# A change to a kernel

A Trainium2 kernel in Tile for eight cores. Each change is traced through the code before it is run; then its result is given, and at the end why.

## The inputs

From the reference program:

~~~python
kernel_name = 'mk_adj_preln_d2_adj_128_656e69'
~~~

The reference program's inputs, by name, type and shape, before any split over the cores:

~~~text
x: bfloat16 [16, 1024, 128]
adj: bfloat16 [16, 1024, 1024]
nodemask: bfloat16 [16, 1024]
L0_gnn_weight: bfloat16 [4, 128, 128]
L0_gnn_w_ih: bfloat16 [4, 384, 128]
L0_gnn_w_hh: bfloat16 [4, 384, 128]
L0_gnn_b_ih: bfloat16 [4, 384]
L0_gnn_b_hh: bfloat16 [4, 384]
L1_gnn_W: bfloat16 [4, 128, 128]
L1_gnn_b: bfloat16 [4, 128]
L1_gnn_gamma: bfloat16 [4, 128]
L1_gnn_beta: bfloat16 [4, 128]
~~~

## The kernel

This version passes the check below.

~~~python
from concourse import mybir
from concourse.libnrt import (
    PhysicalAddress,
    get_dma_mask_from_physical,
    logical_to_physical_core_id,
)
BF = mybir.dt.bfloat16
F32 = mybir.dt.float32
ACT = mybir.ActivationFunctionType
ALU = mybir.AluOpType
EPS = 1e-5
NTOT = 16384.0
def input_shard_spec():
    c = ("core_a", "core_b", "hbm")
    return {"x": (c, None, None), "adj": (c, None, None), "nodemask": (c, None)}
def kernel(tc, ins, outs):
    nc = tc.nc
    out = outs[0]
    x, adj, nodemask = ins["x"], ins["adj"], ins["nodemask"]
    v, s_, pe, gp, sp = nc.vector, nc.scalar, nc.tensor, nc.gpsimd, nc.sync
    with (
        tc.sbuf_pool(name="const", bufs=1) as cp,
        tc.sbuf_pool(name="work", bufs=2) as wp,
        tc.sbuf_pool(name="state", bufs=4) as hp,
        tc.tile_pool(name="dram", bufs=1, space=mybir_dram()) as dp,
        tc.psum_pool(name="psA", bufs=2) as psA,
        tc.psum_pool(name="psG", bufs=1) as psG,
        tc.psum_pool(name="psT", bufs=2) as psT,
    ):
        E = mybir.EngineType
        xs = [cp.tile([128, 8, 128], BF, name=f"x{b}") for b in range(2)]
        xr = [cp.tile([128, 8, 128], BF, name=f"xr{b}") for b in range(2)]
        A = [cp.tile([128, 8, 1024], BF, name=f"A{b}") for b in range(2)]
        AT = [cp.tile([128, 8, 1024], BF, name=f"AT{b}") for b in range(2)]
        wn = [cp.tile([128, 3, 128], BF, name=f"wn{j}") for j in range(2)]
        w0n = cp.tile([128, 128], BF, name="w0n")
        rows = cp.tile([36, 128], BF, name="rows")
        wT = {nm: cp.tile([128, 4, 384], BF, name=f"{nm}T") for nm in ("w_ih", "w_hh")}
        W0T = cp.tile([128, 4, 128], BF, name="W0T")
        W1 = cp.tile([128, 4, 128], BF, name="W1")
        bbc = cp.tile([128, 384], BF, name="bbc")
        maskb = cp.tile([128, 2, 1024], BF, name="maskb")
        def load_x(b):
            for h in range(2):
                sp.dma_start(
                    out=xs[b][:, h * 4 : h * 4 + 4, :],
                    in_=x[b, h * 512 : (h + 1) * 512, :].rearrange("(p k) c -> p k c", k=4),
                )
        def load_A(b, hf, k):
            sp.dma_start(
                out=A[b][:, k : k + 4, hf * 512 : (hf + 1) * 512],
                in_=adj[b, k * 128 : (k + 4) * 128, hf * 512 : (hf + 1) * 512].rearrange("(p k) n -> p k n", k=4),
            )
        def load_AT(i):
            sp.dma_start(out=AT[i // 8][:, i % 8, :],
                         in_=adj[i // 8, :, (i % 8) * 128 : (i % 8 + 1) * 128], transpose=True)
        with tc.manual_schedule(engines={E.SP}):
            load_x(0)
            load_A(0, 0, 0)
            sp.dma_start(out=wn[0][:], in_=ins["L0_gnn_w_ih"][0].rearrange("(p g) d -> p g d", g=3))
            sp.dma_start(out=w0n[:], in_=ins["L0_gnn_weight"][0])
            load_A(0, 1, 0)
            load_A(0, 0, 4)
            sp.dma_start(out=wn[1][:], in_=ins["L0_gnn_w_hh"][0].rearrange("(p g) d -> p g d", g=3))
            load_x(1)
            load_A(0, 1, 4)
            for hf in range(2):
                for k in (0, 4):
                    load_A(1, hf, k)
        ident = cp.tile([128, 128], BF, name="ident")
        identf = cp.tile([128, 128], F32, name="identf")
        ones = cp.tile([128, 128], F32, name="ones")
        negsq = cp.tile([128, 128], F32, name="negsq")
        gp.memset(ones[:], 1.0)
        gp.affine_select(out=identf[:], in_=ones[:], compare_op=ALU.is_equal, fill=0.0, base=0,
                         pattern=[[-1, 128]], channel_multiplier=1)
        gp.dma_start(out=rows[0:12, :], in_=ins["L0_gnn_b_ih"][:, :].rearrange("l (g p) -> (l g) p", p=128))
        gp.dma_start(out=rows[12:24, :], in_=ins["L0_gnn_b_hh"][:, :].rearrange("l (g p) -> (l g) p", p=128))
        gp.dma_start(out=rows[24:28, :], in_=ins["L1_gnn_gamma"][:, :])
        gp.dma_start(out=rows[28:32, :], in_=ins["L1_gnn_beta"][:, :])
        gp.dma_start(out=rows[32:36, :], in_=ins["L1_gnn_b"][:, :])
        mhalf = cp.tile([128, 4], F32, name="mhalf")
        gp.memset(mhalf[:], -0.5)
        epsT = cp.tile([128, 1], F32, name="epsT")
        v.memset(epsT[:], EPS)
        dummy = cp.tile([128, 1], F32, name="dummy")
        dummy2 = cp.tile([128, 1], F32, name="dummy2")
        al = [cp.tile([128, 8, 14 if i == 3 else 8], F32, name=f"al{i}") for i in range(4)]
        gp.memset(al[3][:], 0.0)
        hNt = [[cp.tile([128, 8, 132], BF, name=f"hN{b}{j}") for j in range(2)] for b in range(2)]
        for b in range(2):
            for j in range(2):
                gp.memset(hNt[b][j][:, :, 128:129], 1.0)
        def gq(q):
            return A[q // 2][:].rearrange("p k n -> p (k n)")[:, (q % 2) * 3584 : (q % 2 + 1) * 3584].rearrange(
                "p (r e) -> p r e", r=7
            )
        class LN:
            def __init__(self, src, dst4, use_sqrt, ndve, late=False, ks=range(4)):
                self.late = late
                self.ks, self.sl = ks, slice(ks[0], ks[-1] + 1)
                self.src, self.dst, self.use_sqrt, self.nact = src, dst4, use_sqrt, 4 - ndve
                self.mv = wp.tile([128, 4, 2], F32, name="lnmv")
                self.st = wp.tile([128, 4, 6], F32, name="lnst")
                self.rs = wp.tile([128, 4], F32, name="lnrs")
                self.nm = wp.tile([128, 4], F32, name="lnnm")
            def bn(self, ks):
                for k in ks:
                    v.bn_stats(out=self.st[:, k, :], in_=self.src(k))
            def stats(self):
                self.bn(self.ks)
                self.aggr()
            def aggr(self):
                for k in self.ks:
                    v.bn_aggr(out=self.mv[:, k, :], in_=self.st[:, k, :])
                if not self.late:
                    self.stats2()
            def stats2(self):
                sl = self.sl
                if self.use_sqrt:
                    self.sd = wp.tile([128, 4], F32, name="lnsd")
                    s_.activation(self.sd[:, sl], self.mv[:, sl, 1], ACT.Sqrt, bias=epsT[:])
                else:
                    v.tensor_scalar(self.rs[:, sl], self.mv[:, sl, 1], EPS, None, ALU.add)
                    gp.tensor_tensor(self.rs[:, sl], self.rs[:, sl], mhalf[:, sl], ALU.pow)
            def scale(self):
                sl = self.sl
                if self.use_sqrt:
                    v.reciprocal(self.rs[:, sl], self.sd[:, sl])
                v.scalar_tensor_tensor(out=self.nm[:, sl], in0=self.mv[:, sl, 0], scalar=-1.0, in1=self.rs[:, sl],
                                       op0=ALU.mult, op1=ALU.mult)
            def apply(self, ks=None):
                rs, nm, na = self.rs, self.nm, self.nact
                for k in ks or self.ks:
                    if k < na:
                        s_.activation(self.dst[:, k, :], self.src(k), ACT.Relu, bias=nm[:, k : k + 1], scale=rs[:, k : k + 1])
                        continue
                    v.tensor_scalar(self.dst[:, k, :], self.src(k), rs[:, k : k + 1], nm[:, k : k + 1], ALU.mult, ALU.add)
                    if k % 2 == 1:
                        v.tensor_scalar(self.dst[:, k - 1 : k + 1, :], self.dst[:, k - 1 : k + 1, :], 0.0, None, ALU.max)
        def a_mm(p, lhs, rhs, hf, ks):
            for k in ks:
                pe.matmul(p[:], lhs[:, k, 0:128], rhs[:, k, hf * 512 : (hf + 1) * 512], start=(k == 0), stop=(k == 7))
        hT = [None, None]
        hNd = [None, None]
        cols = cp.tile([128, 36], F32, name="cols")
        brz = cp.tile([128, 12], F32, name="brz")
        nb = cp.tile([128, 384], BF, name="nb")
        weff = cp.tile([128, 4, 384], BF, name="weff")
        hz = [cp.tile([128, 1024], BF, name=f"hz{b}") for b in range(2)]
        nz = [cp.tile([128, 1024], BF, name=f"nz{b}") for b in range(2)]
        hmT = [cp.tile([128, 1024], BF, name=f"hmT{b}") for b in range(2)]
        hN = [hNt[0][0], hNt[1][0]]
        xT = cp.tile([128, 512], BF, name="xT")
        hzx = cp.tile([128, 512], BF, name="hzx")
        degc = cp.tile([128, 16], F32, name="degc")
        degb = cp.tile([128, 2048], F32, name="degb")
        def make_weff(l):
            p = psT.tile([128, 512], F32, name="pt")
            pe.matmul(p[:, 0:384], W0T[:, l, :], wT["w_ih"][:, l, :], start=True, stop=True)
            s_.copy(weff[:, l, :], p[:, 0:384])
        def input_ln(b, ndve):
            hNd[b] = hp.tile([128, 8, 128], BF, name=f"hNd{b}", bufs=2)
            return [LN(lambda k, h=h: xs[b][:, h * 4 + k, :], hNd[b][:, h * 4 : h * 4 + 4, :], b == 0, ndve[h])
                    for h in range(2)]
        def input_T(b, h, evac):
            p = psT.tile([128, 512], F32, name="pt")
            for kk in range(4):
                pe.matmul(p[:, kk * 128 : (kk + 1) * 128], hNd[b][:, h * 4 + kk, :], ident[:], start=True, stop=True)
            evac(hT[b][:, h * 512 : (h + 1) * 512], p[:])
        def weights0(j):
            nm = ("w_ih", "w_hh")[j]
            p = psG.tile([128, 512], F32, name=("pr", "pz")[j])
            for g in range(3):
                pe.matmul(p[:, g * 128 : (g + 1) * 128], wn[j][:, g, :], ident[:], start=True, stop=True)
            if j == 0:
                pe.matmul(p[:, 384:512], w0n[:], ident[:], start=True, stop=True)
                s_.copy(W0T[:, 0, :], p[:, 384:512])
            s_.copy(wT[nm][:, 0, :].rearrange("d (p g) -> d g p", g=3),
                    p[:, 0:384].rearrange("d (g p) -> d g p", g=3))
        def biases():
            if True:
                pc = psT.tile([128, 512], F32, name="pt")
                pe.matmul(pc[:, 0:36], rows[:], ident[0:36, 0:36], start=True, stop=True)
                s_.copy(cols[:], pc[:, 0:36])
                v.tensor_add(brz[:], cols[:, 0:12], cols[:, 12:24])
        def load_w(dst, nm):
            sp.dma_start(out=dst[:, 1:4, :].rearrange("d l g -> d (l g)"),
                         in_=ins[nm][1:4].rearrange("l g d -> (l g) d"), transpose=True)
        class Gate:
            def __init__(self, b, l, hf, mT, hnew, hNnew):
                self.b, self.l, self.hf, self.mT, self.hnew, self.hNnew = b, l, hf, mT, hnew, hNnew
                self.sl = slice(hf * 512, (hf + 1) * 512)
                self.h = hT[b]
            def mm(self, wi_first=False):
                self.wi_first = wi_first
                self.mm_a()
                self.mm_b()
            def mm_a(self):
                wi, wh = weff[:, self.l, :], wT["w_hh"][:, self.l, :]
                mT = self.mT
                hv = self.h[:, self.sl]
                if self.l == 3:
                    hv = hv.rearrange("c (k p) -> c p k", k=4)
                self.pr = psG.tile([128, 512], F32, name="pr")
                self.pz = psG.tile([128, 512], F32, name="pz")
                if self.hf == 1 and self.b == 1 and self.l == 3:
                    self.px = psA.tile([128, 512], F32, name="pa")
                    self.ph = psA.tile([128, 512], F32, name="pa")
                elif self.hf == 0:
                    self.px = psG.tile([128, 512], F32, name="px")
                    self.ph = psG.tile([128, 512], F32, name="ph")
                else:
                    self.px = psT.tile([128, 512], F32, name="pt")
                    self.ph = psT.tile([128, 512], F32, name="pt")
                if self.wi_first:
                    pe.matmul(self.pr[:], wi[:, 0:128], mT[:], start=True, stop=False)
                    pe.matmul(self.px[:], wi[:, 256:384], mT[:], start=True, stop=True)
                    pe.matmul(self.pr[:], wh[:, 0:128], hv, start=False, stop=True)
                    pe.matmul(self.ph[:], wh[:, 256:384], hv, start=True, stop=True)
                    self.hv = hv
                    return
                pe.matmul(self.pr[:], wh[:, 0:128], hv, start=True, stop=False)
                pe.matmul(self.pr[:], wi[:, 0:128], mT[:], start=False, stop=True)
                pe.matmul(self.ph[:], wh[:, 256:384], hv, start=True, stop=True)
                pe.matmul(self.px[:], wi[:, 256:384], mT[:], start=True, stop=True)
                self.hv = hv
            def mm_b(self):
                wi, wh = weff[:, self.l, :], wT["w_hh"][:, self.l, :]
                pe.matmul(self.pz[:], wh[:, 128:256], self.hv, start=True, stop=False)
                pe.matmul(self.pz[:], wi[:, 128:256], self.mT[:], start=False, stop=True)
            def r(self):
                l = self.l
                self.rt = wp.tile([128, 512], BF, name="r")
                s_.activation(self.rt[:], self.pr[:], ACT.Sigmoid, bias=brz[:, l * 3 : l * 3 + 1])
            def t(self, split=False):
                l = self.l
                self.tt = wp.tile([128, 512], F32, name="t")
                v.scalar_tensor_tensor(out=self.tt[:], in0=self.ph[:], scalar=cols[:, 12 + l * 3 + 2 : 12 + l * 3 + 3],
                                       in1=self.rt[:], op0=ALU.add, op1=ALU.mult)
                if not split:
                    self.t2()
            def t2(self):
                v.tensor_add(self.tt[:], self.tt[:], self.px[:])
            def z(self):
                l = self.l
                self.zt = wp.tile([128, 512], BF, name="z")
                s_.activation(self.zt[:], self.pz[:], ACT.Sigmoid, bias=brz[:, l * 3 + 1 : l * 3 + 2])
            def n(self):
                l = self.l
                self.nt = wp.tile([128, 512], BF, name="n")
                s_.activation(self.nt[:], self.tt[:], ACT.Tanh, bias=cols[:, l * 3 + 2 : l * 3 + 3])
            def blend(self):
                b, sl, n, hf = self.b, self.sl, self.nt, self.hf
                d = wp.tile([128, 512], BF, name="d")
                v.tensor_sub(d[:], self.h[:, sl], n[:])
                v.tensor_mul(d[:], self.zt[:], d[:])
                v.tensor_add(self.hnew[:, sl], n[:], d[:])
                sp.dma_start(out=self.hNnew[:, hf * 4 : hf * 4 + 4, :], in_=self.hnew[:, sl], transpose=True)
            def pre_zm(self, e):
                self.zm = wp.tile([128, 512], BF, name="zm")
                e.tensor_tensor(self.zm[:], self.zt[:], maskb[:, self.b, self.sl], ALU.mult)
            def pre_hz(self, e):
                nat = lambda t: t.rearrange("c (p k) -> c p k", k=4)
                e.tensor_tensor(nat(hz[self.b][:, self.sl]), self.h[:, self.sl].rearrange("c (k p) -> c p k", k=4),
                                nat(self.zm[:]), ALU.mult)
            def pre_cm(self, e):
                self.c = wp.tile([128, 512], BF, name="cm")
                e.tensor_tensor(self.c[:], maskb[:, self.b, self.sl], self.zm[:], ALU.subtract)
            def pre(self):
                self.pre_zm(v)
                self.pre_hz(gp)
                self.pre_cm(v)
            def post(self):
                v.tensor_mul(nz[self.b][:, self.sl], self.nt[:], self.c[:])
        def bnd_x(b, hf):
            p = psT.tile([128, 512], F32, name="pt")
            pe.matmul(p[:], ident[:], xr[b][:, hf * 4 : hf * 4 + 4, :].rearrange("p k c -> p (k c)"), start=True, stop=False)
            return p
        def bnd_T(b, hf, p=None, parts=(range(4),), mid=None):
            lead = (b, hf) == (0, 0)
            if lead:
                p = psT.tile([128, 512], F32, name="pt")
            else:
                p = p or bnd_x(b, hf)
            for src in (hzx if lead else hz[b], nz[b]):
                if src is nz[b] and mid is not None:
                    mid()
                for kk in range(4):
                    k = hf * 4 + kk
                    pe.matmul(p[:, kk * 128 : (kk + 1) * 128], src[:, k * 128 : (k + 1) * 128], ident[:],
                              start=(lead and src is hzx and kk == 0), stop=(src is nz[b] and kk == 3))
            r = [LN(lambda k: p[:, k * 128 : (k + 1) * 128], hN[b][:, hf * 4 : hf * 4 + 4, 0:128], b == 1,
                    4 if b == 0 and hf == 1 else 0, b == 1, ks) for ks in parts]
            return r if len(r) > 1 else r[0]
        def rowsum(i, on_act):
            b, k = i // 8, i % 8
            if on_act:
                junk = wp.tile([128, 1024], BF, name="junka")
                s_.activation(junk[:], A[b][:, k, :], ACT.Copy, scale=-1.0, accum_out=degc[:, i : i + 1])
            else:
                junk = wp.tile([128, 1024], BF, name="junk")
                v.tensor_scalar(junk[:], A[b][:, k, :], -1.0, 0.0, ALU.mult, ALU.add, accum_out=degc[:, i : i + 1])
        def deg_finish():
            degd = dp.tile([2048], F32, name="degd")
            sp.dma_start(out=degd[:].rearrange("(g p k) -> p g k", g=4, k=4), in_=degc[:].rearrange("p (g k) -> p g k", k=4))
            sp.dma_start(out=degb[:], in_=degd[:].partition_broadcast(128))
        def evac_m(hf, p, l=0):
            m = wp.tile([128, 512], BF, name=f"mT{hf}")
            if l == 3:
                s_.copy(m[:], p[:])
            else:
                s_.copy(m[:].rearrange("c (k p) -> c k p", k=4), p[:].rearrange("c (p k) -> c k p", k=4))
            return m
        def step(b, l, nsum, nAT, hooks={}, pas=None, m0=None):
            hook = lambda nm: hooks[nm]() if nm in hooks else None
            if pas is not None:
                a_mm(pas[1], hNd[b], A[b], 1, range(8))
            else:
                pas = [psA.tile([128, 512], F32, name="pa") for _ in range(2)]
                a_mm(pas[0], hNd[b], A[b], 0, range(8))
                m0 = evac_m(0, pas[0], l)
                if nsum > 0:
                    rowsum(cnt[0], True)
                    cnt[0] += 1
                a_mm(pas[1], hNd[b], A[b], 1, range(4))
                if b == 0:
                    make_weff(l)
                hook("m")
                hook("a")
                a_mm(pas[1], hNd[b], A[b], 1, range(4, 7))
                hook("a2")
                a_mm(pas[1], hNd[b], A[b], 1, [7])
            hnew = hNnew = None
            if l < 3:
                hnew = hp.tile([128, 1024], BF, name=f"hT{b}", bufs=2)
                hNnew = hp.tile([128, 8, 128], BF, name=f"hNd{b}", bufs=2)
            g0 = Gate(b, l, 0, m0, hnew, hNnew)
            g0.mm()
            m1 = evac_m(1, pas[1], l)
            hook("g0")
            g1 = Gate(b, l, 1, m1, hnew, hNnew)
            g0.r()
            g0.z()
            hook("t0")
            g0.t()
            if l == 3:
                g1.mm()
                g0.pre()
                gp.tensor_tensor(hzx[:], hz[0][:, 0:512], xT[:], ALU.add)
                g1.r()
                g1.t()
                g0.n()
                g1.z()
                g0.post()
                g1.n()
                g1.pre()
                return g1
            g1.mm()
            g1.r()
            hook("t1")
            g1.t()
            g0.n()
            g1.z()
            hook("n0")
            g0.blend()
            g1.n()
            hook("n1")
            g1.blend()
            for j in range(nsum - 1 if l > 0 else nsum):
                rowsum(cnt[0], False)
                cnt[0] += 1
            for _ in range(nAT):
                load_AT(cnt[1])
                cnt[1] += 1
            if l < 3:
                hT[b] = hnew
                hNd[b] = hNnew
        def finish_uT(b, hf, p, st):
            u = wp.tile([128, 512], BF, name=f"u{b}{hf}")
            if st is None:
                s_.copy(u[:], p[:])
            else:
                s, tps = st
                tp = tps[b * 2 + hf]
                v.scalar_tensor_tensor(out=u[:], in0=p[:], scalar=s[:], in1=tp[:], op0=ALU.mult, op1=ALU.add)
            return u
        def emit_W(b, i, us, mid=None, evac=True, rest=None):
            evs = []
            dst = hNt[b][(i + 1) % 2]
            def half(hf):
                if b == 0 and i == 0:
                    p = psG.tile([128, 512], F32, name=("px", "pz")[hf])
                else:
                    p = psT.tile([128, 512], F32, name="pt")
                for kk in range(4):
                    pe.matmul(p[:, kk * 128 : (kk + 1) * 128], us[hf][:, kk * 128 : (kk + 1) * 128], W1[:, i, :],
                              start=True, stop=True)
                evs.append(lambda: v.tensor_tensor(
                    out=dst[:, hf * 4 : hf * 4 + 4, 0:128],
                    in0=p[:].rearrange("p (k c) -> p k c", k=4),
                    in1=nb[:, i * 128 : (i + 1) * 128].unsqueeze(1).to_broadcast([128, 4, 128]),
                    op=ALU.max,
                ))
                if evac:
                    evs[-1]()
            half(0)
            if rest is not None:
                rest.append(lambda: half(1))
            else:
                if mid is not None:
                    mid()
                half(1)
            hN[b] = dst
            return evs
        cnt = [0, 0]
        with tc.manual_schedule(engines={E.PE, E.Activation, E.DVE, E.SP, E.Pool}):
            wz = cp.tile([128, 512], BF, name="wz")
            v.memset(wz[:], 0.0)
            pw = psG.tile([128, 512], F32, name="ph")
            for _ in range(10):
                pe.matmul(pw[:], wz[:, 0:128], wz[:], start=True, stop=True)
            v.tensor_copy(ident[:], identf[:])
            pas = [psA.tile([128, 512], F32, name="pa") for _ in range(2)]
            lns = input_ln(0, (2, 4))
            hT[0] = hp.tile([128, 1024], BF, name="hT0", bufs=2)
            lns[0].stats()
            lns[1].bn([0, 1])
            lns[0].scale()
            lns[0].apply()
            a_mm(pas[0], hNd[0], A[0], 0, range(4))
            lns[1].bn([2, 3])
            lns[1].aggr()
            weights0(0)
            input_T(0, 0, s_.copy)
            s_.activation(dummy[:], W0T[:, 0, 0:1], ACT.Sigmoid, scale=0.0)
            lns[1].scale()
            lns[1].apply()
            a_mm(pas[1], hNd[0], A[0], 1, range(4))
            make_weff(0)
            a_mm(pas[0], hNd[0], A[0], 0, range(4, 8))
            m0 = evac_m(0, pas[0])
            weights0(1)
            lns = input_ln(1, (2, 2))
            lns[0].stats()
            input_T(0, 1, v.tensor_copy)
            biases()
            hnew = hp.tile([128, 1024], BF, name="hT0", bufs=2)
            hNnew = hp.tile([128, 8, 128], BF, name="hNd0", bufs=2)
            g0 = Gate(0, 0, 0, m0, hnew, hNnew)
            g0.mm(True)
            lns[1].bn([0, 1])
            g0.r()
            lns[0].scale()
            lns[0].apply()
            lns[1].bn([2, 3])
            lns[1].aggr()
            g0.z()
            g0.t(True)
            a_mm(pas[1], hNd[0], A[0], 1, range(4, 8))
            m1 = evac_m(1, pas[1])
            pas = [psA.tile([128, 512], F32, name="pa") for _ in range(2)]
            a_mm(pas[0], hNd[1], A[1], 0, range(4))
            lns[1].scale()
            lns[1].apply()
            g0.t2()
            g1 = Gate(0, 0, 1, m1, hnew, hNnew)
            g1.mm()
            g1.r()
            g0.n()
            a_mm(pas[0], hNd[1], A[1], 0, range(4, 8))
            m0 = evac_m(0, pas[0])
            g1.t()
            g1.z()
            hT[1] = hp.tile([128, 1024], BF, name="hT1", bufs=2)
            for h in range(2):
                sp.dma_start(out=hT[1][:, h * 512 : (h + 1) * 512].rearrange("c (k p) -> c k p", k=4),
                             in_=hNd[1][:, h * 4 : h * 4 + 4, :].rearrange("p k c -> p (k c)"), transpose=True)
            g1.n()
            load_w(W0T, "L0_gnn_weight")
            load_w(wT["w_ih"], "L0_gnn_w_ih")
            g0.blend()
            g1.blend()
            load_w(wT["w_hh"], "L0_gnn_w_hh")
            hT[0], hNd[0] = hnew, hNnew
            def load_xr(b):
                sp.dma_start(out=xr[b][:].rearrange("p (h k) c -> p h k c", h=2), in_=x[b].rearrange("(h k p) c -> p h k c", h=2, k=4))
            step(1, 0, 3, 3, pas=pas, m0=m0)
            for b in range(2):
                sp.dma_start(out=maskb[:, b, :], in_=nodemask[b, :].partition_broadcast(128))
            step(0, 1, 3, 3)
            sp.dma_start(out=xT[:], in_=x[0, 0:512, :], transpose=True)
            load_xr(0)
            step(1, 1, 3, 3)
            load_xr(1)
            step(0, 2, 3, 3)
            sp.dma_start(out=W1[:], in_=ins["L1_gnn_W"][:, :, :].rearrange("l c d -> c l d"))
            sp.dma_start(out=bbc[:], in_=ins["L1_gnn_b"][0:3, :].flatten().partition_broadcast(128))
            step(1, 2, 3, 4)
            v.tensor_scalar(negsq[:], identf[:], -NTOT * NTOT, None, ALU.mult)
            v.tensor_scalar(nb[:], bbc[:], -1.0, None, ALU.mult)
            g03 = step(0, 3, 1, 0)
            pas = [psA.tile([128, 512], F32, name="pa") for _ in range(2)]
            a_mm(pas[0], hNd[1], A[1], 0, range(8))
            m0 = evac_m(0, pas[0], 3)
            a_mm(pas[1], hNd[1], A[1], 1, range(4))
            deg_finish()
            bl0 = bnd_T(0, 0)
            g03.post()
            bl0.stats()
            a_mm(pas[1], hNd[1], A[1], 1, range(4, 8))
            bl1 = bnd_T(0, 1)
            m1 = evac_m(1, pas[1], 3)
            g0 = Gate(1, 3, 0, m0, None, None)
            g1 = Gate(1, 3, 1, m1, None, None)
            g0.mm()
            g0.r()
            bl1.stats()
            g0.z()
            bl0.scale()
            bl0.apply(range(1))
            g0.t(True)
            g0.pre_zm(v)
            g0.pre_hz(gp)
            bl1.scale()
            g0.t2()
            g1.mm()
            g1.r()
            bl0.apply(range(1, 4))
            g0.pre_cm(gp)
            g0.n()
            g1.z()
            g1.t(True)
            bl1.apply(range(2))
            g1.t2()
            g1.n()
            g0.post()
            g1.pre_zm(v)
            g1.pre_hz(gp)
            bl1.apply(range(2, 4))
            gp.tensor_copy(dummy2[:], al[3][:, 0, 0:1])
            us = {}
            p00 = psG.tile([128, 512], F32, name="ph")
            p01 = psG.tile([128, 512], F32, name="pr")
            p10 = psA.tile([128, 512], F32, name="pa")
            p11 = psA.tile([128, 512], F32, name="pa")
            s_.activation(dummy[:], g1.nt[:, 0:1], ACT.Sqrt, scale=0.0, bias=1.0)
            for k in range(6):
                if k == 3:
                    px0 = bnd_x(1, 0)
                if k == 5:
                    q0 = bnd_T(1, 0, px0)
                a_mm(p00, hN[0], AT[0], 0, [k])
                a_mm(p01, hN[0], AT[0], 1, [k])
            px1 = bnd_x(1, 1)
            a_mm(p00, hN[0], AT[0], 0, range(6, 8))
            us[0, 0] = finish_uT(0, 0, p00, None)
            a_mm(p01, hN[0], AT[0], 1, range(6, 8))
            q0.stats()
            q0.stats2()
            us[0, 1] = finish_uT(0, 1, p01, None)
            g1.pre_cm(v)
            q0.scale()
            g1.post()
            q0.apply()
            fin_w = []
            evs = emit_W(0, 0, [us[0, 0], us[0, 1]], evac=False, rest=fin_w)
            q1 = bnd_T(1, 1, px1, (range(2), range(2, 4)), fin_w[0])
            evs[0]()
            q1[0].stats()
            q1[0].stats2()
            q1[1].bn(range(2, 4))
            q1[1].aggr()
            q1[1].stats2()
            q1[0].scale()
            q1[1].scale()
            evs[1]()
            q1[0].apply()
            q1[1].apply()
            for k in range(4):
                a_mm(p10, hN[1], AT[1], 0, [k])
                a_mm(p11, hN[1], AT[1], 1, [k])
            a_mm(p10, hN[1], AT[1], 0, range(4, 8))
            us[1, 0] = finish_uT(1, 0, p10, None)
            a_mm(p11, hN[1], AT[1], 1, range(4, 8))
            us[1, 1] = finish_uT(1, 1, p11, None)
        with tc.collective(replica_groups=[list(range(8))], shared_outs=[t[:] for t in al] + [A[0][:], A[1][:]], sems=20) as cc:
            def hm_final(b, h):
                sl = slice(h * 512, (h + 1) * 512)
                v.scalar_tensor_tensor(out=hmT[b][:, sl], in0=hz[b][:, sl], scalar=cols[:, 31:32], in1=nz[b][:, sl],
                                       op0=ALU.add, op1=ALU.add)
            def exchange(i, st, mid=None):
                inc = cc.remote_dma_broadcast_einops(al[i][:], st[:], remote_sem=cc.sems[i], repeat="R p f -> S p R f")
                cc.wait_inc(cc.sems[i], inc, acquire=[al[i][:]])
                if mid is not None:
                    mid()
                mm = wp.tile([128, 2], F32, name="mm")
                v.tensor_reduce(mm[:], al[i][:].rearrange("p r (f q) -> p f r q", f=2), mybir.AxisListType.XY, ALU.add)
                var = wp.tile([128, 1], F32, name="var")
                v.scalar_tensor_tensor(out=var[:], in0=mm[:, 0:1], scalar=mm[:, 0:1], in1=mm[:, 1:2],
                                       op0=ALU.mult, op1=ALU.subtract)
                if i == 3:
                    nmean = wp.tile([128, 1], F32, name="nmean")
                    v.tensor_scalar(nmean[:], mm[:, 0:1], -1.0 / NTOT, None, ALU.mult)
                    v.tensor_scalar(var[:], var[:], 0.0, EPS * NTOT * NTOT, ALU.min, ALU.subtract)
                    v.reciprocal(var[:], var[:])
                    return var, nmean
                v.tensor_scalar(var[:], var[:], -1.0 / (NTOT * NTOT), 0.0, ALU.mult, ALU.max)
                sd = wp.tile([128, 1], F32, name="sd")
                s_.activation(sd[:], var[:], ACT.Sqrt, bias=epsT[:])
                mean = wp.tile([128, 1], F32, name="mean")
                v.tensor_scalar(mean[:], mm[:, 0:1], 1.0 / NTOT, None, ALU.mult)
                s = wp.tile([128, 1], F32, name="sS")
                v.reciprocal(s[:], sd[:])
                v.tensor_mul(s[:], s[:], cols[:, 24 + i : 25 + i])
                nt = wp.tile([128, 1], F32, name="nT")
                v.scalar_tensor_tensor(out=nt[:], in0=mean[:], scalar=s[:], in1=cols[:, 28 + i : 29 + i],
                                       op0=ALU.mult, op1=ALU.subtract)
                return s, nt
            def gram(b, pg, ks, first=True, last=True):
                for k in ks:
                    pe.matmul(pg[:, 0:129], hN[b][:, k, 0:128], hN[b][:, k, 0:129], start=(k == 0 and first),
                              stop=(k == 7 and last))
            def squares(b):
                h = hN[b]
                sq = wp.tile([128, 8, 128], BF, name="sq", bufs=1)
                for hf in range(2):
                    s_.activation(sq[:, hf * 4 : hf * 4 + 4, :], h[:, hf * 4 : hf * 4 + 4, 0:128], ACT.Square, scale=NTOT**0.5)
                h4 = wp.tile([128, 4, 128], BF, name="h4", bufs=1)
                gp.tensor_tensor(h4[:], h[:, 0:4, 0:128], h[:, 4:8, 0:128], ALU.add)
                h2 = wp.tile([128, 2, 128], BF, name="h2", bufs=1)
                gp.tensor_tensor(h2[:], h4[:, 0:2, :], h4[:, 2:4, :], ALU.add)
                return [(sq, 8), (h2, 2)]
            def moments(b, parts, pg, cs):
                one = hN[b][:, 0, 128:129]
                for (a, n), c in zip(parts, cs):
                    for k in range(n):
                        pe.matmul(pg[:, c : c + 1], a[:, k, :], one, start=(k == 0), stop=(k == n - 1))
            st3 = cp.tile([128, 14], F32, name="st3")
            gp.memset(st3[:, 6:7], 0.0)
            h3 = [cp.tile([128, 1024], BF, name=f"h3{b}") for b in range(2)]
            def emit_W3(j, b, c0, n, u):
                hs = h3[b][:, c0 : c0 + n]
                p = psT.tile([128, 512], F32, name="pt") if j % 2 == 0 else psA.tile([128, 512], F32, name="pa")
                pe.matmul(p[:, 0:n], W1[:, 3, :], u, start=True, stop=True)
                s_.activation(hs, p[:, 0:n], ACT.Relu, bias=cols[:, 35:36], accum_out=st3[:, j : j + 1])
                return j, hs, n
            def square3(a, on_act=False, c=slice(0, 512), col=None):
                j, hs, n = a
                hs = hs[:, c.start : min(n, c.stop)]
                n = min(n, c.stop) - c.start
                acc = st3[:, 7 + j : 8 + j] if col is None else st3[:, col : col + 1]
                if on_act:
                    sj = wp.tile([128, 512], BF, name="sja")
                    s_.activation(sj[:, 0:n], hs, ACT.Square, scale=NTOT**0.5, accum_out=acc)
                    return
                sj = wp.tile([128, 512], BF, name="sj")
                v.scalar_tensor_tensor(out=sj[:, 0:n], in0=hs, scalar=NTOT, in1=hs, op0=ALU.mult, op1=ALU.mult,
                                       accum_out=acc)
            parts = [(0, 0, 2), (0, 2, 4), (1, 0, 4), (2, 0, 4), (3, 0, 4)]
            def out_acc(j):
                q, k0, k1 = parts[j]
                if j == 1:
                    p = psA.tile([128, 512], F32, name="pa")
                else:
                    p = psG.tile([128, 512], F32, name=("px", None, "ph", "pr", "pz")[j])
                pe.matmul(p[:, 0 : (k1 - k0) * 128], ident[:],
                          xs[q // 2][:, (q % 2) * 4 + k0 : (q % 2) * 4 + k1, :].rearrange("p k c -> p (k c)"),
                          start=True, stop=False)
                for kk in range(k0, k1):
                    pe.matmul(p[:, (kk - k0) * 128 : (kk - k0 + 1) * 128],
                              hmT[q // 2][:, (q % 2) * 512 : (q % 2 + 1) * 512].rearrange("c (p k) -> c k p", k=4)[:, kk, :], ident[:],
                              start=False, stop=False)
                return p
            with tc.manual_schedule(engines={E.PE, E.DVE, E.Activation}):
                for i in range(1, 4):
                    sT = None
                    p00 = psA.tile([128, 512], F32, name="pa")
                    p01 = psA.tile([128, 512], F32, name="pa")
                    p10 = psG.tile([128, 512], F32, name="pr")
                    p11 = psG.tile([128, 512], F32, name="pz") if i < 3 else None
                    if i > 0:
                        pg = psG.tile([128, 512], F32, name="ph")
                        if i == 1:
                            gram(0, pg, range(8), last=False)
                        else:
                            sq0 = squares(0)
                        k0 = 2 if i == 1 else 3
                        emit_W(1, i - 1, [us[1, 0], us[1, 1]], lambda: a_mm(p00, hN[0], AT[0], 0, range(k0)))
                        if i < 3:
                            hm_final(i - 1, 0)
                        k1 = k0 + (3 if i == 1 else 1)
                        a_mm(p00, hN[0], AT[0], 0, range(k0, k1))
                        gram(1, pg, range(4), first=i > 1)
                        if i > 1:
                            pm = psG.tile([128, 512], F32, name="px")
                            moments(0, sq0, pm, (1, 0))
                        gram(1, pg, range(4, 8))
                        st = wp.tile([128, 8], F32, name="st")
                        v.memset(st[:], 0.0)
                        gj = wp.tile([128, 128], F32, name="gj")
                        if i > 1:
                            v.tensor_copy(st[:, 3:5], pm[:, 0:2])
                        v.tensor_copy(st[:, 2:3], pg[:, 128:129])
                        v.scalar_tensor_tensor(out=gj[:], in0=pg[:, 0:128], scalar=NTOT, in1=identf[:], op0=ALU.mult,
                                               op1=ALU.mult, accum_out=st[:, 5:6])
                        s, nt = exchange(i - 1, st, (lambda: hm_final(i - 1, 1)) if i < 3 else None)
                        tps = []
                        for q in range(4):
                            tp = wp.tile([128, 512], F32, name="Tp", bufs=4)
                            if i == 3 and q == 0:
                                v.tensor_scalar(tp[:], degb[:, 0:512], nt[:], None, ALU.mult)
                            else:
                                s_.activation(tp[:], degb[:, q * 512 : (q + 1) * 512], ACT.Copy, scale=nt[:])
                            tps.append(tp)
                        sT = (s, tps)
                        a_mm(p00, hN[0], AT[0], 0, range(k1, 8))
                    a_mm(p01, hN[0], AT[0], 1, range(8))
                    us[0, 0] = finish_uT(0, 0, p00, sT)
                    us[0, 1] = finish_uT(0, 1, p01, sT)
                    w = []
                    a_mm(p10, hN[1], AT[1], 0, range(6))
                    if i == 3:
                        w.append(emit_W3(0, 0, 0, 512, us[0, 0][:]))
                    a_mm(p10, hN[1], AT[1], 0, range(6, 8))
                    us[1, 0] = finish_uT(1, 0, p10, sT)
                    if i < 3:
                        a_mm(p11, hN[1], AT[1], 1, range(4))
                        emit_W(0, i, [us[0, 0], us[0, 1]])
                        a_mm(p11, hN[1], AT[1], 1, range(4, 8))
                        us[1, 1] = finish_uT(1, 1, p11, sT)
                        continue
                    u11 = wp.tile([128, 512], BF, name="u11")
                    w.append(emit_W3(1, 0, 512, 512, us[0, 1][:]))
                    square3(w[0])
                    square3(w[1], True)
                    pieces = ((0, 256), (256, 384), (384, 512))
                    for j, (c0, c1) in enumerate(pieces):
                        p = psG.tile([128, 512], F32, name=("px", "pz", "pr")[j])
                        for k in range(8):
                            pe.matmul(p[:, 0 : c1 - c0], hN[1][:, k, 0:128], AT[1][:, k, 512 + c0 : 512 + c1],
                                      start=(k == 0), stop=(k == 7))
                        v.scalar_tensor_tensor(out=u11[:, c0:c1], in0=p[:, 0 : c1 - c0], scalar=s[:],
                                               in1=tps[3][:, c0:c1], op0=ALU.mult, op1=ALU.add)
                        if j == 0:
                            w.append(emit_W3(2, 1, 0, 512, us[1, 0][:]))
                        if j == 2:
                            square3(w[2], c=slice(256, 512), col=13)
                        if j == 1:
                            square3(w[2], c=slice(0, 256))
                            w.append(emit_W3(3, 1, 512, 256, u11[:, 0:256]))
                    c0, c1 = pieces[1]
                    w.append(emit_W3(4, 1, 512 + c0, c1 - c0, u11[:, c0:c1]))
                    square3(w[4], True)
                    po = [out_acc(0)]
                    c0, c1 = pieces[2]
                    w.append(emit_W3(5, 1, 512 + c0, c1 - c0, u11[:, c0:c1]))
                    square3(w[3])
                    square3(w[5])
                    po += [out_acc(j) for j in range(1, 5)]
                ys, yqs = [], []
                with tc.manual_schedule(engines={E.PE, E.DVE, E.Activation}):
                    nrv, nmean = exchange(3, st3)
                    hcs = [wp.tile([128, 512], BF, name="hc", bufs=4) for _ in range(4)]
                    diag = wp.tile([128, 128], BF, name="diag")
                    s_.activation(diag[:], negsq[:], ACT.Sqrt, scale=nrv[:])
                    def center(q):
                        h = h3[q // 2][:, (q % 2) * 512 : (q % 2 + 1) * 512]
                        v.tensor_scalar(hcs[q][:], h, nmean[:], cols[:, 27:28], ALU.add, ALU.mult)
                    for q in range(4):
                        center(q)
                    for j, (q, k0, k1) in enumerate(parts):
                        n = (k1 - k0) * 128
                        for kk in range(k0, k1):
                            pe.matmul(po[j][:, (kk - k0) * 128 : (kk - k0 + 1) * 128],
                                      hcs[q][:].rearrange("c (p k) -> c k p", k=4)[:, kk, :], diag[:],
                                      start=False, stop=(kk == k1 - 1))
                        if j != 1:
                            yq = cp.tile([128, 512], BF, name=f"y{q}")
                        y = yq[:, k0 * 128 : k1 * 128]
                        if j in (0, 1, 3):
                            s_.copy(y, po[j][:, 0:n])
                        else:
                            v.tensor_copy(y, po[j][:, 0:n])
                        ys.append(y)
                        if j != 1:
                            yqs.append(yq)
            outr = out.rearrange("(r b) (h p k) c -> b h p r k c", b=2, h=2, k=4)
            chunks = [(0, 0, 128), (1, 0, 128)] + [(j, h * 64, h * 64 + 64) for j in range(2, 5) for h in range(2)]
            def rx(j):
                q, k0, k1 = parts[j]
                return gq(q)[:, :, k0 * 128 : k1 * 128]
            def store(e, j, p0, p1, r0, r1, src):
                q, k0, k1 = parts[j]
                e.dma_start(out=outr[q // 2, q % 2][p0:p1, r0:r1, k0:k1],
                            in_=src.rearrange("p r (k c) -> p r k c", c=128))
            for arm in tc.SwitchCoreId([E.Pool, E.SP, E.Activation]):
                me = arm.logical % 8
                if me == 0:
                    cc.wait_entry_barrier(synchronizes=[A[0][:], A[1][:]])
                    def own(q):
                        (sp, gp, sp, s_)[q].dma_start(out=outr[q // 2, q % 2][:, 0, :],
                                                        in_=yqs[q][:].rearrange("p (k c) -> p k c", k=4))
                    def near(i):
                        j, p0, p1 = chunks[i]
                        cc.wait_inc(cc.sems[4 + i], 48, acquire=[rx(j)[p0:p1, 0:3, :]])
                        store(sp, j, p0, p1, 1, 4, rx(j)[p0:p1, 0:3, :])
                    def far(i):
                        j, p0, p1 = chunks[i]
                        cc.wait_inc(cc.sems[12 + i], 32, acquire=[rx(j)[p0:p1, 3:7, :]])
                        store(s_, j, p0, p1, 4, 8, rx(j)[p0:p1, 3:7, :])
                    for q in range(4):
                        own(q)
                    for j in range(8):
                        near(j)
                        far(j)
                    continue
                tgt = logical_to_physical_core_id(arm.logical - me, arm.node_id_4, trn_type="TRN2")
                pa_ = PhysicalAddress.from_phys(tgt, node_id=arm.node_id_4)
                mask = get_dma_mask_from_physical(arm.pa.phys, tgt)
                for i, (j, p0, p1) in enumerate(chunks):
                    cc.remote_dma(rx(j)[p0:p1, me - 1, :], ys[j][p0:p1, :], remote_sem=cc.sems[(4 if me < 4 else 12) + i],
                                  pid=pa_.pnc, routing_id=pa_.rid, dma_engine_mask=mask)
def mybir_dram():
    import concourse.bass as bass
    return bass.MemoryType.DRAM
~~~

## The check

Each version is built for the chip and then run in the instruction-level simulator with its race detector on. The run must end, and the outputs must be finite and agree with the reference within bounds. A version can fail by a data race, a semaphore race, a deadlock, NaN or inf, wrong values, a read of memory that it has not written, or a refusal by the build. The simulator fills memory that was never written with NaN and refuses most reads of bytes that still belong to an earlier tile. Tile gives a tile its slot at its first write; tiles of one tag take their slots in the order in which the code first writes them, while other ready work may be reordered; a deadlock over slots is found when the kernel is built. The race detector takes semaphore waits and drains, with what follows from them, as order. Queue order serves between TensorE's matmuls and transposes, except in the row-tile case below; on another engine it does not order a compute instruction's write after an earlier compute instruction's read, whatever the distance. It also counts as data races, when nothing orders them, two engines on one PSUM bank and 32-partition quadrant, reads included; two matmuls from different row tiles of one tiling mode into one bank and quadrant; and two Pool instructions in which different Q7 cores both read or both write the same 16 partitions, the cores being counted from each operand's start partition. A wait on an engine's compute instruction covers its earlier compute instructions. Most reads of SBUF or PSUM bytes last written under another tensor's name are refused, padding included.

## Change 1, to the kernel above

~~~diff
--- before.py
+++ after.py
@@ -584,14 +584,14 @@
             us[1, 0] = finish_uT(1, 0, p10, None)
             a_mm(p11, hN[1], AT[1], 1, range(4, 8))
             us[1, 1] = finish_uT(1, 1, p11, None)
-        with tc.collective(replica_groups=[list(range(8))], shared_outs=[t[:] for t in al] + [A[0][:], A[1][:]], sems=20) as cc:
+        with tc.collective(replica_groups=[list(range(8))], shared_outs=[t[:] for t in al] + [A[0][:], A[1][:]], sems=16) as cc:
             def hm_final(b, h):
                 sl = slice(h * 512, (h + 1) * 512)
                 v.scalar_tensor_tensor(out=hmT[b][:, sl], in0=hz[b][:, sl], scalar=cols[:, 31:32], in1=nz[b][:, sl],
                                        op0=ALU.add, op1=ALU.add)
             def exchange(i, st, mid=None):
-                inc = cc.remote_dma_broadcast_einops(al[i][:], st[:], remote_sem=cc.sems[i], repeat="R p f -> S p R f")
-                cc.wait_inc(cc.sems[i], inc, acquire=[al[i][:]])
+                inc = cc.remote_dma_broadcast_einops(al[i][:], st[:], remote_sem=cc.sems[12 + i], repeat="R p f -> S p R f")
+                cc.wait_inc(cc.sems[12 + i], inc, acquire=[al[i][:]])
                 if mid is not None:
                     mid()
                 mm = wp.tile([128, 2], F32, name="mm")
@@ -803,11 +803,11 @@
                                                         in_=yqs[q][:].rearrange("p (k c) -> p k c", k=4))
                     def near(i):
                         j, p0, p1 = chunks[i]
-                        cc.wait_inc(cc.sems[4 + i], 48, acquire=[rx(j)[p0:p1, 0:3, :]])
+                        cc.wait_inc(cc.sems[i], 48, acquire=[rx(j)[p0:p1, 0:3, :]])
                         store(sp, j, p0, p1, 1, 4, rx(j)[p0:p1, 0:3, :])
                     def far(i):
                         j, p0, p1 = chunks[i]
-                        cc.wait_inc(cc.sems[12 + i], 32, acquire=[rx(j)[p0:p1, 3:7, :]])
+                        cc.wait_inc(cc.sems[8 + i], 32, acquire=[rx(j)[p0:p1, 3:7, :]])
                         store(s_, j, p0, p1, 4, 8, rx(j)[p0:p1, 3:7, :])
                     for q in range(4):
                         own(q)
@@ -819,7 +819,7 @@
                 pa_ = PhysicalAddress.from_phys(tgt, node_id=arm.node_id_4)
                 mask = get_dma_mask_from_physical(arm.pa.phys, tgt)
                 for i, (j, p0, p1) in enumerate(chunks):
-                    cc.remote_dma(rx(j)[p0:p1, me - 1, :], ys[j][p0:p1, :], remote_sem=cc.sems[(4 if me < 4 else 12) + i],
+                    cc.remote_dma(rx(j)[p0:p1, me - 1, :], ys[j][p0:p1, :], remote_sem=cc.sems[(0 if me < 4 else 8) + i],
                                   pid=pa_.pnc, routing_id=pa_.rid, dma_engine_mask=mask)
 def mybir_dram():
     import concourse.bass as bass
~~~

### Trace

1. The diff, hunk by hunk.
 - `sems=20` becomes `sems=16`: valid indices 0 to 15.
 - `exchange`: both the broadcast and its wait move from `cc.sems[i]` to `cc.sems[12 + i]`, i = 0..3, so 12..15. Buffers `al[0..3]` are unchanged.
 - `near`: from `4 + i` to `i`, i = 0..7, so 0..7.
 - `far`: from `12 + i` to `8 + i`, so 8..15.
 - The senders' `remote_sem`: from base 4 or 12 to base 0 or 8. No tile, PSUM bank, tag or shape changes.

2. Index bounds. `chunks` has 2 + 3*2 = 8 entries. The largest index is 8 + 7 = 15 for far and 12 + 3 = 15 for the exchange. Both are inside 16, so no access is out of range.

3. Pairing of senders and waits. Cores 1..3 take `(0 if me < 4 else 8) + i`, base 0, and core 0 waits on `cc.sems[i]` for 48, 16 from each of three. Cores 4..7 use base 8 and `cc.sems[8 + i]` waits for 32, 8 from each of four. Trips: i = 0 gives 0 and 8, i = 3 gives 3 and 11, i = 7 gives 7 and 15. The amounts are those of the old code, so every wait has its senders.

4. Overlap. Near holds 0..7 alone. Far 0..3 holds 8..11 alone. Far 4..7 holds 12..15, which are also exchanges 0..3. On core 0 each of these four semaphores now receives two groups: the eight-core broadcast of `al[i]`, and 32 from cores 4..7 for chunk 4 + i. Before, the groups were 0..3 and 12..19, disjoint.

5. Question: can a far increment from core 4 reach sems[12] while core 0 still waits for exchange 0? Core 4 sends `ys[j]` only after its PSUM result `po[j]` got `hcs` and `diag`, which need `nrv, nmean = exchange(3, st3)`. That wait needs core 0's `st3`. Core 0's `st3` comes from `emit_W3` on `us`, whose `finish_uT` uses `s` and `tps` from exchange 2, and exchange 2's `st` rests on `emit_W` of tensors built with exchange 1, and so on back to exchange 0. So core 0 passed its waits on sems[12], [13] and [14] before it could send `st3`, and hence before core 4's far sends. These three are ordered by data through the cores.

6. Same question for sems[15]: exchange 3 against chunk 7. Core 4 leaves its own exchange 3 once all eight `st3` contributions have landed in core 4's `al[3]`. That proves core 0 has sent its `st3`; it does not prove that core 0 has received everyone's. Core 1's broadcast has separate destinations, and its part for core 0 may land later than its part for core 4. The Trainium skill's page on DMA says that the engines finish independently and that nothing orders DMAs across the 16 engines, only the full completion count does.

7. Following that schedule: core 0 sits in `cc.wait_inc(cc.sems[15], inc, acquire=[al[3][:]])` lacking core 1's share. Core 4 centres, multiplies by `diag`, copies `ys[4]` and runs `cc.remote_dma(..., remote_sem=cc.sems[8 + 7])`, adding 8. Cores 5..7 can add 8 each, 32 in all. The count then passes `inc` with increments of chunk 7 in place of core 1's. The same DMA page warns of exactly this for two DMAs in flight on one semaphore, and asks for one per in-flight slot.

8. Does another line order core 4's send after core 0's wait? `cc.wait_entry_barrier(synchronizes=[A[0][:], A[1][:]])` names entry to the collective and the A buffers, not the end of exchange 3; no acknowledgement from core 0 stands between `exchange(3, st3)` and the senders' loop. The chunk order puts i = 7 last, which is only elapsed time. Nothing printed closes it.

9. Other direction: the far(7) wait for 32 follows exchange 3's wait on core 0. If `wait_inc` counts on from the earlier wait, the total of both groups is needed, so the later wait is complete. The exposed wait is the first one. Near waits and `rx` regions are unaffected.

10. Weighing: indices, amounts and pairs close, and sems 12..14 close by the chain of exchanges. sems[15] on core 0 has two unordered groups of increments against one wait. A read of `al[3]` before core 1's data is a consequence, met after the semaphore condition itself. The forecast is a semaphore race at exchange 3 on core 0.

Verdict before the run: it fails with a semaphore race (chance of passing: 10 in 100).

### Result

The version failed with a semaphore race.

~~~text
concourse.bass_interp.WorkerRaceCondition: Worker process crashed during simulation: 1 (exit code 1)
Worker 1 raised bass_rust.SemaphoreRace: core 7 (I-1674) increments semaphore 116:collective_15_88 from 16 to 24 and is ordered neither after DVE's earlier waits for it nor after every update those waits counted: on hardware it may be what one of them saw instead.
~~~

## Trying a fix

Steps 6 and 7 found it: collective_15 is `cc.sems[15]`; core 7's 8, from 16 to 24, is chunk 7's send, and DVE's wait is `exchange(3, st3)`. Exchange 3 needs a slot without chunk sends; exchanges 0 to 2 can keep sharing, so one extra semaphore suffices.

~~~diff
--- before.py
+++ after.py
@@ -585,5 +585,5 @@
             a_mm(p11, hN[1], AT[1], 1, range(4, 8))
             us[1, 1] = finish_uT(1, 1, p11, None)
-        with tc.collective(replica_groups=[list(range(8))], shared_outs=[t[:] for t in al] + [A[0][:], A[1][:]], sems=16) as cc:
+        with tc.collective(replica_groups=[list(range(8))], shared_outs=[t[:] for t in al] + [A[0][:], A[1][:]], sems=17) as cc:
             def hm_final(b, h):
                 sl = slice(h * 512, (h + 1) * 512)
@@ -591,6 +591,6 @@
                                        op0=ALU.add, op1=ALU.add)
             def exchange(i, st, mid=None):
-                inc = cc.remote_dma_broadcast_einops(al[i][:], st[:], remote_sem=cc.sems[12 + i], repeat="R p f -> S p R f")
-                cc.wait_inc(cc.sems[12 + i], inc, acquire=[al[i][:]])
+                inc = cc.remote_dma_broadcast_einops(al[i][:], st[:], remote_sem=cc.sems[13 + i], repeat="R p f -> S p R f")
+                cc.wait_inc(cc.sems[13 + i], inc, acquire=[al[i][:]])
                 if mid is not None:
                     mid()
~~~

Exchange 3 alone uses slot 16, which is inside 17. Exchanges 0 to 2 share 13 to 15 with far chunks 5 to 7. A far send follows its core's exchange 3, hence core 0's `st3`, which follows core 0's DVE waits for exchanges 0 to 2. The remaining risk is the padding of slots 13 to 15 at the join on cores 1 to 7, if it is not ordered after those waits; this weighs moderately. Chance of passing: 82 in 100.

The patched version passed the check.

The run confirms that exchange 3 on `cc.sems[16]`, apart from the chunk sends, removes the reported race; it was not run on a chip. The patch cures the fault and adds no wait. It gives up one of the four semaphores saved and one of the four shared slots: chunk 4 now has slot 12 to itself. The padding risk that the forecast named for slots 13 to 15 did not show.

## Why change 1 failed

The rule comes from the message: a later increment must be ordered after the earlier waits, or after every update those waits counted. Before the change, exchange and chunk groups used disjoint indices.

On a chip this is a real, timing-dependent hazard (not run): `al[3]` could be reduced without one core's share. The Trainium skill's DMA page reports stale reads when DMAs in flight share a semaphore.

The trace in hindsight. The forecast before the first run was right. Step 6 decided it: a full `al[3]` on a far core says nothing about arrivals at core 0. Step 7 supplies the increments.

One statement in step 7 is false: "core 0 sits in `cc.wait_inc(cc.sems[15], inc, acquire=[al[3][:]])`". That call executes nothing by default; the DVE `tensor_reduce` of `al[3]` waits for the count. Step 7 left `inc` without a number. The broadcast adds 2 per sender, 16 in all, so with one share missing core 0 stands at 14. One far increment is enough, since 14 + 8 = 22.

Step 9 rested on a guess, "If `wait_inc` counts on from the earlier wait"; the message does not test it.

The result confirms 8 per far sender and the collision on index 15. The patched version shares 13 to 15 between exchanges 0 to 2 and chunks 5 to 7, and its pass agrees with the chain of exchanges in step 5.

To carry over. When semaphores of a collective are merged, check for each shared index that the later sender's increment is ordered after the receiving core's earlier wait, or after every increment on that core which the wait counted. The sender having finished its own copy of the same exchange shows neither.
